# A change to a kernel

A Trainium2 kernel in Tile for eight cores. Each change is traced through the code before it is run; then its result is given, and at the end why.

## The kernel

This version passes the check below. Lines that stand in the diff are not repeated here, as marked.

~~~python
import numpy as np
import concourse.bass as bass
from concourse import mybir
from concourse.libnrt import (
    PhysicalAddress,
    get_dma_mask_from_physical,
    logical_to_physical_core_id,
)
BF = mybir.dt.bfloat16
FP = mybir.dt.float32
FR = mybir.dt.float32r
HF = mybir.dt.float16
AF = mybir.ActivationFunctionType
ALU = mybir.AluOpType
P = 128
NE = 9
def input_shard_spec():
    return {
        "x": (("core_a", "core_b"), "hbm", None),
        "ctx_1024": (("core_a", "core_b"), None, None),
    }
def kernel(tc, ins, outs):
    nc = tc.nc
    out = outs[0].rearrange("b s d -> (b s) d")
    with (
        tc.tile_pool(name="const", bufs=1) as cp,
        tc.tile_pool(name="work", bufs=2) as wp,
        tc.tile_pool(name="ptp", bufs=3) as ptp,
        tc.tile_pool(name="ps_s", bufs=2, space=bass.MemoryType.PSUM) as ps_s,
# ... lines 30 to 330 stand in the diff
~~~

## The check

Each version is built for the chip and then run in the instruction-level simulator with its race detector on. The run must end, and the outputs must be finite and agree with the reference within bounds. A version can fail by a data race, a semaphore race, a deadlock, NaN or inf, wrong values, a read of memory that it has not written, or a refusal by the build. The simulator fills memory that was never written with NaN and refuses most reads of bytes that still belong to an earlier tile. Tile gives a tile its slot at its first write; tiles of one tag take their slots in the order in which the code first writes them, while other ready work may be reordered; a deadlock over slots is found when the kernel is built.

## Change 1, to the kernel above

~~~diff
--- before.py
+++ after.py
@@ -30,301 +30,398 @@
         tc.tile_pool(name="ps_o", bufs=1, space=bass.MemoryType.PSUM) as ps_o,
         tc.tile_pool(name="ps_w", bufs=3, space=bass.MemoryType.PSUM) as ps_w,
     ):
-        def bank(shape, dt=FP):
-            return ps_w.tile(shape, dt, tag="w", name="w")
-        x_sb = cp.tile([P, 2, 256], BF, name="x_sb")
-        nc.scalar.dma_start(out=x_sb[:], in_=ins["x"][0].rearrange("(h p) d -> p h d", p=P))
-        rows = cp.tile([40, P], BF, name="rows")
-        nc.scalar.dma_start(out=rows[0:2, :], in_=ins["L0_xattn_bq"].rearrange("(c p) -> c p", p=P))
-        wT = {}
-        ctxT = cp.tile([P, 2, 1024], BF, name="ctxT")
-        def load_wT(n):
-            t = cp.tile([P, 2, 256], BF, name="wT_" + n)
+        with tc.manual_schedule():
+            body(tc, nc, ins, out, cp, wp, ptp, ps_s, ps_o, ps_w)
+def body(tc, nc, ins, out, cp, wp, ptp, ps_s, ps_o, ps_w):
+    def bank(shape, dt=FP):
+        return ps_w.tile(shape, dt, tag="w", name="w")
+    def const(shape, dt, name):
+        return cp.tile(shape, dt, name=name)
+    row = lambda n: ins[n].rearrange("(a b) -> a b", a=1)
+    half = lambda n: ins[n].rearrange("(c p) d -> p c d", p=P)
+    x_sb = const([P, 2, 256], BF, "x_sb")
+    ctx = const([P, 8, 256], BF, "ctx")
+    wn = {n: const([P, 2, 256], BF, "wn_" + n) for n in ("Wk", "Wq", "Wv", "Wo")}
+    xs = ins["x"][0].rearrange("(h p) d -> p h d", p=P)
+    cs = ins["ctx_1024"][0].rearrange("(k p) d -> p k d", p=P)
+    nc.sync.dma_start(out=x_sb[:, 0, :], in_=xs[:, 0, :])
+    nc.scalar.dma_start(out=wn["Wk"][:], in_=half("L0_xattn_Wk"))
+    nc.sync.dma_start(out=ctx[:, 0:2, :], in_=cs[:, 0:2, :])
+    nc.scalar.dma_start(out=wn["Wq"][:], in_=half("L0_xattn_Wq"))
+    nc.sync.dma_start(out=ctx[:, 2:4, :], in_=cs[:, 2:4, :])
+    nc.sync.dma_start(out=ctx[:, 4:8, :], in_=cs[:, 4:8, :])
+    nc.sync.dma_start(out=wn["Wv"][:], in_=half("L0_xattn_Wv"))
+    nc.sync.dma_start(out=x_sb[:, 1, :], in_=xs[:, 1, :])
+    nc.sync.dma_start(out=wn["Wo"][:], in_=half("L0_xattn_Wo"))
+    nc.scalar.preload_act_table(AF.Exp)
+    ident32 = const([P, P], FP, "ident32")
+    ident = const([P, P], BF, "ident")
+    identh = const([P, P], HF, "identh")
+    hm = const([P, 8], FP, "hm")
+    nc.gpsimd.memset(ident32[:], 1.0)
+    nc.gpsimd.affine_select(out=ident32[:], in_=ident32[:], compare_op=ALU.is_equal, fill=0.0, base=0, pattern=[[-1, P]], channel_multiplier=1)
+    brow = const([P, 3, 256], BF, "brow")
+    nc.vector.memset(brow[:], 0.0)
+    nc.gpsimd.dma_start(out=brow[0:1, 0, :], in_=row("L0_xattn_bq"))
+    nc.gpsimd.dma_start(out=brow[0:1, 1, :], in_=row("L0_xattn_bv"))
+    nc.gpsimd.memset(hm[:], 1.0)
+    nc.gpsimd.affine_select(out=hm[:], in_=hm[:], compare_op=ALU.is_ge, fill=0.0, base=0, pattern=[[-16, 8]], channel_multiplier=1)
+    nc.gpsimd.affine_select(out=hm[:], in_=hm[:], compare_op=ALU.is_ge, fill=0.0, base=15, pattern=[[16, 8]], channel_multiplier=-1)
+    mhalf = const([P, 2], FP, "mhalf")
+    nc.vector.memset(mhalf[:], -0.5)
+    ebase = const([P, 8], FP, "ebase")
+    nc.vector.memset(ebase[:], float(np.e))
+    nc.vector.tensor_copy(ident[:], ident32[:])
+    nc.vector.tensor_copy(identh[:], ident32[:])
+    V = const([P, 8, 16, 17], BF, "V")
+    nc.vector.memset(V[:, :, :, 16:17], 1.0)
+    b1_pad = const([P, 512], BF, "b1_pad")
+    b2_pad = const([P, 256], BF, "b2_pad")
+    nc.vector.memset(b1_pad[:], 0.0)
+    nc.vector.memset(b2_pad[:], 0.0)
+    one0 = lambda n: ident[:, 0:1].to_broadcast([P, n])
+    gts = const([P, 2], BF, "gts")
+    gateb = const([P, 8], BF, "gateb")
+    gatew = const([P, 2, 8], BF, "gatew")
+    w1 = const([P, 2, NE, 512], BF, "w1")
+    w2 = const([P, 2, NE, 256], BF, "w2")
+    nc.sync.dma_start(out=brow[0:1, 2, :], in_=row("L0_xattn_bo"))
+    nc.sync.dma_start(out=gts[:, 0:1], in_=row("g_xattn").to_broadcast([P, 1]))
+    nc.sync.dma_start(out=gts[:, 1:2], in_=row("g_ffn").to_broadcast([P, 1]))
+    nc.sync.dma_start(out=gateb[:], in_=row("L0_ffn_gate_b").to_broadcast([P, 8]))
+    nc.sync.dma_start(out=gatew[:], in_=ins["L0_ffn_gate_w"].rearrange("(c p) e -> p c e", p=P))
+    nc.sync.dma_start(out=b1_pad[0:8, :], in_=ins["L0_ffn_rb1"][:, :])
+    nc.sync.dma_start(out=b1_pad[8:9, :], in_=ins["L0_ffn_sb1"][:, :])
+    nc.sync.dma_start(out=b2_pad[0:8, :], in_=ins["L0_ffn_rb2"][:, :])
+    nc.sync.dma_start(out=b2_pad[8:9, :], in_=ins["L0_ffn_sb2"][:, :])
+    for c in range(2):
+        nc.sync.dma_start(out=w1[:, c, 8, :], in_=ins["L0_ffn_sw1"][0][c * P:(c + 1) * P, :])
+    for c in range(2):
+        nc.sync.dma_start(out=w1[:, c, 0:8, :], in_=ins["L0_ffn_rw1"][:, c * P:(c + 1) * P, :].rearrange("e p f -> p e f"))
+    for c in range(2):
+        nc.sync.dma_start(out=w2[:, c, 8, :], in_=ins["L0_ffn_sw2"][0][c * P:(c + 1) * P, :])
+        nc.sync.dma_start(out=w2[:, c, 0:8, :], in_=ins["L0_ffn_rw2"][:, c * P:(c + 1) * P, :].rearrange("e p f -> p e f"))
+    def norm(src, dst):
+        st = wp.tile([P, 6], FP, tag="st", name="st")
+        mv = wp.tile([P, 2], FP, tag="mv", name="mv")
+        ve = wp.tile([P, 1], FP, tag="ve", name="ve")
+        rs = wp.tile([P, 1], FP, tag="rs", name="rs")
+        nc.vector.bn_stats(st[:], src)
+        nc.vector.bn_aggr(mv[:], st[:])
+        nc.vector.tensor_scalar(ve[:], mv[:, 1:2], 1e-5, None, op0=ALU.add)
+        nc.gpsimd.tensor_tensor(rs[:], ve[:], mhalf[:, 0:1], op=ALU.pow)
+        nc.vector.tensor_scalar(dst, src, mv[:, 0:1], rs[:], op0=ALU.subtract, op1=ALU.mult)
+    wT = {n: const([P, 2, 256], BF, "wT_" + n) for n in ("Wk", "Wq", "Wv")}
+    woR = const([P, 2, 256], FR, "woR")
+    ctxT = const([P, 2, 1024], BF, "ctxT")
+    KT = const([P, 2, 1024], BF, "KT")
+    QT = const([P, 2, 2, P], BF, "QT")
+    QX = const([P, 2, 2, 8, P], BF, "QX")
+    xn = const([P, 2, 256], HF, "xn")
+    xnT = const([P, 2, 2, P], HF, "xnT")
+    def t_weight(n, copy):
+        pt = bank([P, 2, 256], BF)
+        for o in range(2):
             for c in range(2):
-                nc.sync.dma_start_transpose(t[:, c, :], ins["L0_xattn_" + n][:, c * P:(c + 1) * P])
-            wT[n] = t
-        load_wT("Wk")
-        for c in range(2):
-            nc.sync.dma_start_transpose(ctxT[:, c, :], ins["ctx_1024"][0][:, c * P:(c + 1) * P])
-        load_wT("Wq")
-        load_wT("Wv")
-        load_wT("Wo")
-        eye = np.eye(P, dtype=np.float32)
-        hmask = (np.arange(P)[:, None] // 16 == np.arange(8)[None, :]).astype(np.float32)
-        ident_d = nc.inline_tensor(eye, name="ident_f32")
-        hm_d = nc.inline_tensor(hmask, name="hmask_f32")
-        ident = cp.tile([P, P], BF, name="ident")
-        nc.gpsimd.dma_start(out=ident[:], in_=ident_d[:, :])
-        ident32 = cp.tile([P, P], FP, name="ident32")
-        nc.gpsimd.dma_start(out=ident32[:], in_=ident_d[:, :])
-        identh = cp.tile([P, P], HF, name="identh")
-        nc.vector.tensor_copy(identh[:], ident[:])
-        hm = cp.tile([P, 8], FP, name="hm")
-        nc.gpsimd.dma_start(out=hm[:], in_=hm_d[:, :])
-        nc.scalar.dma_start(out=rows[2:4, :], in_=ins["L0_xattn_bv"].rearrange("(c p) -> c p", p=P))
-        nc.scalar.dma_start(out=rows[4:36, :], in_=ins["L0_ffn_rb1"].rearrange("e (c p) -> (e c) p", p=P))
-        nc.scalar.dma_start(out=rows[36:40, :], in_=ins["L0_ffn_sb1"].rearrange("e (c p) -> (e c) p", p=P))
-        gts = cp.tile([P, 2], BF, name="gts")
-        nc.gpsimd.dma_start(out=gts[:, 0:1], in_=ins["g_xattn"].rearrange("(a b) -> a b", a=1).to_broadcast([P, 1]))
-        nc.gpsimd.dma_start(out=gts[:, 1:2], in_=ins["g_ffn"].rearrange("(a b) -> a b", a=1).to_broadcast([P, 1]))
-        gateb = cp.tile([P, 8], BF, name="gateb")
-        nc.gpsimd.dma_start(out=gateb[:], in_=ins["L0_ffn_gate_b"].rearrange("(a b) -> a b", a=1).to_broadcast([P, 8]))
-        gatew = cp.tile([P, 2, 8], BF, name="gatew")
-        nc.gpsimd.dma_start(out=gatew[:], in_=ins["L0_ffn_gate_w"].rearrange("(c p) e -> p c e", p=P))
-        bo_pad = cp.tile([P, 256], BF, name="bo_pad")
-        b2_pad = cp.tile([P, 256], BF, name="b2_pad")
-        nc.vector.memset(bo_pad[:], 0.0)
-        nc.vector.memset(b2_pad[:], 0.0)
-        nc.gpsimd.dma_start(out=bo_pad[0:1, :], in_=ins["L0_xattn_bo"].rearrange("(a b) -> a b", a=1))
-        nc.gpsimd.dma_start(out=b2_pad[0:8, :], in_=ins["L0_ffn_rb2"][:, :])
-        nc.gpsimd.dma_start(out=b2_pad[8:9, :], in_=ins["L0_ffn_sb2"][:, :])
-        w1 = cp.tile([P, 2, NE, 512], BF, name="w1")
-        w2 = cp.tile([P, 2, NE, 256], BF, name="w2")
-        for c in range(2):
-            nc.sync.dma_start(out=w1[:, c, 8, :], in_=ins["L0_ffn_sw1"][0][c * P:(c + 1) * P, :])
-        for c in range(2):
-            nc.sync.dma_start(out=w1[:, c, 0:8, :], in_=ins["L0_ffn_rw1"][:, c * P:(c + 1) * P, :].rearrange("e p f -> p e f"))
-        for c in range(2):
-            nc.sync.dma_start(out=w2[:, c, 8, :], in_=ins["L0_ffn_sw2"][0][c * P:(c + 1) * P, :])
-            nc.sync.dma_start(out=w2[:, c, 0:8, :], in_=ins["L0_ffn_rw2"][:, c * P:(c + 1) * P, :].rearrange("e p f -> p e f"))
-        mhalf = cp.tile([P, 2], FP, name="mhalf")
-        nc.vector.memset(mhalf[:], -0.5)
-        V = cp.tile([P, 8, 16, 17], BF, name="V")
-        nc.vector.memset(V[:, :, :, 16:17], 1.0)
-        onesrow = cp.tile([P, P], BF, name="onesrow")
-        nc.vector.memset(onesrow[:], 0.0)
-        nc.vector.memset(onesrow[0:1, :], 1.0)
-        recv = cp.tile([P, 2, 8, 256], BF, name="recv")
+                nc.tensor.transpose(pt[:, c, o * P:(o + 1) * P], wn[n][:, o, c * P:(c + 1) * P], ident[:])
+        copy(wT[n][:] if n in wT else woR[:], pt[:])
+    def t_ctx(k0, k1, copies):
+        n = (k1 - k0) * P
+        for c in range(2):
+            pt = bank([P, n], BF)
+            for k in range(k0, k1):
+                nc.tensor.transpose(pt[:, (k - k0) * P:(k - k0 + 1) * P], ctx[:, k, c * P:(c + 1) * P], ident[:])
+            copies[c](ctxT[:, c, k0 * P:k1 * P], pt[:])
+    def t_x(h):
+        norm(x_sb[:, h, :], xn[:, h, :])
+    def t_x2(h):
+        pt = bank([P, 2, P], HF)
+        for c in range(2):
+            nc.tensor.transpose(pt[:, c, :], xn[:, h, c * P:(c + 1) * P], identh[:])
+        nc.vector.tensor_copy(xnT[:, h, :, :], pt[:])
+    def proj_k(m, k0, k1, copy):
+        n = (k1 - k0) * P
+        pk = bank([P, n])
+        for c in range(2):
+            nc.tensor.matmul(pk[:], lhsT=wT["Wk"][:, c, m * P:(m + 1) * P], rhs=ctxT[:, c, k0 * P:k1 * P], start=c == 0, stop=c == 1)
+        copy(KT[:, m, k0 * P:k1 * P], pk[:])
+    def proj_q(m, hv):
+        pq = bank([P, P])
+        nc.tensor.matmul(pq[:], lhsT=brow[:, 0, m * P:(m + 1) * P], rhs=one0(P), start=True, stop=False)
+        for c in range(2):
+            nc.tensor.matmul(pq[:], lhsT=wT["Wq"][:, c, m * P:(m + 1) * P], rhs=xnT[:, hv, c, :], start=False, stop=c == 1)
+        nc.vector.tensor_copy(QT[:, m, hv, :], pq[:])
+    def expand_q(m, hv, hs, act=()):
+        for h in hs:
+            if h in act:
+                nc.scalar.activation(QX[:, m, hv, h, :], QT[:, m, hv, :], AF.Copy, scale=hm[:, h:h + 1])
+            else:
+                nc.vector.tensor_scalar(QX[:, m, hv, h, :], QT[:, m, hv, :], hm[:, h:h + 1], None, op0=ALU.mult)
+    def proj_v(k2, copy):
+        pv = bank([P, 2, 256])
+        for i in range(2):
+            kt = 2 * k2 + i
+            nc.tensor.matmul(pv[:, i, :], lhsT=one0(P), rhs=brow[:, 1, :], start=True, stop=False)
+            for c in range(2):
+                nc.tensor.matmul(pv[:, i, :], lhsT=ctxT[:, c, kt * P:(kt + 1) * P], rhs=wT["Wv"][:, c, :], start=False, stop=c == 1)
+        copy(
+            V[:, 2 * k2:2 * k2 + 2, :, 0:16].rearrange("p a h d -> p (a h) d"),
+            pv[:].rearrange("p a (h d) -> p (a h) d", d=16))
+    def order(g):
+        hv, r = divmod(g, 16)
+        m, r = divmod(r, 8)
+        ktp, hq = divmod(r, 2)
+        return hv, m, ktp, hq
+    Sb, Pb, Ob = {}, {}, {}
+    def score(g):
+        hv, m, ktp, hq = order(g)
+        S = Sb[g] = ps_s.tile([P, 2, 4, P], FP, tag="S", name="S")
+        for i in range(2):
+            kt = 2 * ktp + i
+            nc.tensor.matmul(S[:, i, :, :], lhsT=KT[:, m, kt * P:(kt + 1) * P], rhs=QX[:, m, hv, 4 * hq:4 * hq + 4, :], start=True, stop=True)
+    def expo(g):
+        Pb[g] = ptp.tile([P, 2, 4, P], BF, tag="pt", name="pt")
+        nc.scalar.activation(Pb[g][:], Sb.pop(g)[:], AF.Exp, scale=0.25)
+    def pv(g):
+        hv, m, ktp, hq = order(g)
+        if g % 16 == 0:
+            Ob[hv] = ps_o.tile([P, 16, 17], FP, tag="O", name="O")
+        O, pt = Ob[hv], Pb.pop(g)
+        for i in range(2):
+            kt = 2 * ktp + i
+            for h in range(4):
+                head = m * 8 + hq * 4 + h
+                first = g % 16 == 0 and i == 0 and h == 0
+                nc.tensor.matmul(O[:, head, :], lhsT=pt[:, i, h, :], rhs=V[:, kt, head, :], start=first, stop=kt == 7, skip_group_check=True)
+    tg = const([P, 2], FP, "tg")
+    D = [dict() for _ in range(2)]
+    dv_copy = nc.vector.tensor_copy
+    ac_copy = nc.scalar.copy
+    def out_a(hv):
+        O = Ob[hv]
+        rc = wp.tile([P, 16], FP, tag="rc", name="rc")
+        nc.vector.reciprocal(rc[:], O[:, :, 16])
+        at = D[hv]["at"] = wp.tile([P, 16, 16], FP, tag="at", name="at")
+        nc.vector.tensor_tensor(at[:], O[:, :, 0:16], rc[:].unsqueeze(2).to_broadcast([P, 16, 16]), op=ALU.mult)
+    def out_b(hv):
+        pa = bank([P, 2, P])
+        for c in range(2):
+            nc.tensor.transpose(pa[:, c, :], D[hv]["at"][:, 8 * c:8 * c + 8, :].rearrange("p h d -> p (h d)"), ident32[:])
+        aT = D[hv]["aT"] = wp.tile([P, 2, P], FR, tag="aT", name="aT")
+        (ac_copy if hv else dv_copy)(aT[:], pa[:])
+    def out_c(hv):
+        po = bank([P, 256])
+        nc.tensor.matmul(po[:], lhsT=one0(P), rhs=brow[:, 2, :], start=True, stop=False)
+        for c in range(2):
+            nc.tensor.matmul(po[:], lhsT=D[hv]["aT"][:, c, :], rhs=woR[:, c, :], start=False, stop=c == 1)
+        x1 = D[hv]["x1"] = wp.tile([P, 256], FP, tag="x1", name="x1")
+        nc.vector.scalar_tensor_tensor(x1[:], po[:], tg[:, 0:1], x_sb[:, hv, :], op0=ALU.mult, op1=ALU.add)
+        xn2 = D[hv]["xn2"] = wp.tile([P, 256], HF, tag="xn2", name="xn2")
+        norm(x1[:], xn2[:])
+    def out_d(hv):
+        px = bank([P, 2, P], HF)
+        for c in range(2):
+            nc.tensor.transpose(px[:, c, :], D[hv]["xn2"][:, c * P:(c + 1) * P], identh[:])
+        xT = D[hv]["xT"] = wp.tile([P, 2, P], HF, tag="xT", name="xT")
+        (ac_copy if hv else dv_copy)(xT[:], px[:])
+    def gate_a(hv):
+        xT = D[hv]["xT"]
+        pg = bank([P, 8])
+        for c in range(2):
+            nc.tensor.matmul(pg[:], lhsT=xT[:, c, :], rhs=gatew[:, c, :], start=c == 0, stop=c == 1)
+        lg = wp.tile([P, 8], FP, tag="lg", name="lg")
+        nc.vector.tensor_tensor(lg[:], pg[:], gateb[:], op=ALU.add)
+        m8 = wp.tile([P, 8], FP, tag="m8", name="m8")
+        nc.vector.max(m8[:], lg[:])
+        ld = wp.tile([P, 8], FP, tag="ld", name="ld")
+        nc.vector.tensor_scalar(ld[:], lg[:], m8[:, 0:1], None, op0=ALU.subtract)
+        ex = wp.tile([P, 8], FP, tag="ex", name="ex")
+        nc.gpsimd.tensor_tensor(ex[:], ebase[:], ld[:], op=ALU.pow)
+        mk = wp.tile([P, 8], FP, tag="mk", name="mk")
+        nc.vector.tensor_scalar(mk[:], lg[:], m8[:, 1:2], None, op0=ALU.is_ge)
+        D[hv].update(ex=ex, mk=mk)
+    def gate_b(hv):
+        ex, mk = D[hv]["ex"], D[hv]["mk"]
+        sm = wp.tile([P, 1], FP, tag="sm", name="sm")
+        nc.vector.tensor_reduce(sm[:], ex[:], axis=mybir.AxisListType.X, op=ALU.add)
+        rm = wp.tile([P, 1], FP, tag="rm", name="rm")
+        nc.vector.reciprocal(rm[:], sm[:])
+        cw = cws[hv]
+        nc.vector.scalar_tensor_tensor(cw[:, 0:8], ex[:], rm[:], mk[:], op0=ALU.mult, op1=ALU.mult)
+        cwB = D[hv]["cwB"] = wp.tile([P, 8, P], BF, tag="cwB", name="cwB")
+        for q in range(2):
+            pb = bank([P, 4, P])
+            for e in range(4):
+                nc.tensor.matmul(pb[:, e, :], lhsT=cw[:, 4 * q + e:4 * q + e + 1].to_broadcast([P, P]), rhs=ident[:], start=True, stop=True)
+            (ac_copy if hv else dv_copy)(cwB[:, 4 * q:4 * q + 4, :], pb[:])
+        pw = bank([NE, P], BF)
+        nc.tensor.transpose(pw[:], cw[:], ident[:])
+        nc.vector.tensor_copy(cwT[hv][0:NE, :], pw[:])
+    cws = [const([P, NE], BF, "cw%d" % i) for i in range(2)]
+    cwT = [const([P, P], BF, "cwT%d" % i) for i in range(2)]
+    H = [const([P, NE, 2, P], BF, "H%d" % i) for i in range(2)]
+    yo = [const([P, 256], BF, "yo%d" % i) for i in range(2)]
+    def bias1(ab, e):
+        for f in range(4):
+            nc.tensor.matmul(ab[:, f, :], lhsT=b1_pad[:, f * P:(f + 1) * P], rhs=ident[:, e:e + 1].to_broadcast([P, P]), start=f == 0, stop=False, skip_group_check=True)
+    def up(ab, e, hv):
+        for f in range(4):
+            for c in range(2):
+                nc.tensor.matmul(ab[:, f, :], lhsT=w1[:, c, e, f * P:(f + 1) * P], rhs=D[hv]["xT"][:, c, :], start=False, stop=c == 1, skip_group_check=True)
+    def act(ab, es, hv, silu):
+        n = len(es)
+        sg = wp.tile([P, n, 2, P], BF, tag="sg%d" % n, name="sg")
+        if silu:
+            nc.scalar.activation(sg[:], ab[:, :, 0:2, :], AF.Silu)
+        else:
+            th = wp.tile([P, n, 2, P], BF, tag="th%d" % n, name="th")
+            nc.scalar.activation(th[:], ab[:, :, 0:2, :], AF.Tanh, scale=0.5)
+            nc.gpsimd.tensor_scalar(sg[:], th[:], 0.5, 0.5, op0=ALU.mult, op1=ALU.add)
+        for i, e in enumerate(es):
+            if e < 8:
+                cb = D[hv]["cwB"][:, e:e + 1, :].to_broadcast([P, 2, P])
+                nc.vector.tensor_tensor(sg[:, i], sg[:, i], cb, op=ALU.mult)
+        if not silu:
+            ss = wp.tile([P, n, 2, P], BF, tag="ss%d" % n, name="ss")
+            nc.vector.tensor_tensor(ss[:], ab[:, :, 0:2, :], sg[:], op=ALU.mult)
+            sg = ss
+        e0 = es[0]
+        nc.vector.tensor_tensor(H[hv][:, e0:e0 + n], ab[:, :, 2:4, :], sg[:], op=ALU.mult)
+    def expert(e, hv, silu):
+        ab = bank([P, 1, 4, P])
+        bias1(ab[:, 0], e)
+        up(ab[:, 0], e, hv)
+        act(ab, [e], hv, silu)
+    def down(hv, es, y, last):
+        for e in es:
+            for f in range(2):
+                nc.tensor.matmul(y[:], lhsT=H[hv][:, e, f, :], rhs=w2[:, f, e, :], start=False, stop=last and e == es[-1] and f == 1)
+    def down_start(hv):
+        y = D[hv]["y"] = bank([P, 256])
+        nc.tensor.matmul(y[:], lhsT=cwT[hv][:], rhs=b2_pad[:], start=True, stop=False)
+        return y
+    def finish(hv):
+        nc.vector.scalar_tensor_tensor(yo[hv][:], D[hv]["y"][:], tg[:, 1:2], D[hv]["x1"][:], op0=ALU.mult, op1=ALU.add)
+    t_weight("Wk", ac_copy)
+    t_x(0)
+    t_ctx(0, 2, (ac_copy, dv_copy))
+    t_weight("Wq", ac_copy)
+    proj_k(0, 0, 2, ac_copy)
+    t_x2(0)
+    proj_q(0, 0)
+    expand_q(0, 0, range(4), act=(2, 3))
+    score(0)
+    t_ctx(2, 4, (dv_copy, dv_copy))
+    t_weight("Wv", dv_copy)
+    expand_q(0, 0, range(4, 8))
+    score(1)
+    proj_k(0, 2, 4, dv_copy)
+    proj_v(0, dv_copy)
+    recv = const([P, 2, 8, 256], BF, "recv")
+    fill = {g: [] for g in range(32)}
+    add = lambda g, f, *a, **k: fill[g].append(lambda: f(*a, **k))
+    add(0, t_ctx, 4, 8, (dv_copy, dv_copy))
+    add(1, proj_k, 0, 4, 8, dv_copy)
+    add(1, proj_v, 1, dv_copy)
+    add(2, proj_k, 1, 0, 4, dv_copy)
+    add(3, proj_q, 1, 0)
+    add(3, expand_q, 1, 0, range(4))
+    add(3, proj_v, 2, dv_copy)
+    add(4, expand_q, 1, 0, range(4, 8))
+    add(5, proj_v, 3, dv_copy)
+    add(6, proj_k, 1, 4, 8, dv_copy)
+    add(7, t_x, 1)
+    add(8, t_x2, 1)
+    add(9, proj_q, 0, 1)
+    add(9, expand_q, 0, 1, range(4))
+    add(10, expand_q, 0, 1, range(4, 8))
+    add(11, proj_q, 1, 1)
+    add(11, expand_q, 1, 1, range(4))
+    add(12, expand_q, 1, 1, range(4, 8))
+    add(12, lambda: nc.scalar.activation(tg[:], gts[:], AF.Tanh))
+    add(13, t_weight, "Wo", dv_copy)
+    def late_consts():
         nc.gpsimd.memset(recv[:], 0.0)
-        tg = cp.tile([P, 2], FP, name="tg")
-        nc.scalar.activation(tg[:], gts[:], AF.Tanh)
-        def norm_stats(src, pool, n):
-            st = pool.tile([P, n, 6], FP, tag="st%d" % n, name="st")
-            mv = pool.tile([P, n, 2], FP, tag="mv%d" % n, name="mv")
-            ve = pool.tile([P, n], FP, tag="ve%d" % n, name="ve")
-            rs = pool.tile([P, n], FP, tag="rs%d" % n, name="rs")
-            for i in range(n):
-                nc.vector.bn_stats(st[:, i, :], src[:, i, :])
-                nc.vector.bn_aggr(mv[:, i, :], st[:, i, :])
-            nc.vector.tensor_scalar(ve[:], mv[:, :, 1], 1e-5, None, op0=ALU.add)
-            nc.gpsimd.tensor_tensor(rs[:], ve[:], mhalf[:, 0:n], op=ALU.pow)
-            return mv, rs
-        mv, rs = norm_stats(x_sb, wp, 2)
-        xn = cp.tile([P, 2, 256], HF, name="xn")
-        for i in range(2):
-            nc.vector.tensor_scalar(xn[:, i, :], x_sb[:, i, :], mv[:, i, 0:1], rs[:, i:i + 1], op0=ALU.subtract, op1=ALU.mult)
-        xnT = cp.tile([P, 2, 256], HF, name="xnT")
-        pt = bank([P, 2, 256], HF)
-        for i in range(2):
-            for c in range(2):
-                nc.tensor.transpose(pt[:, c, i * P:(i + 1) * P], xn[:, i, c * P:(c + 1) * P], identh[:])
-        nc.vector.tensor_copy(xnT[:], pt[:])
-        bT = cp.tile([P, 40], FP, name="bT")
-        ptb = bank([P, 40], BF)
-        nc.tensor.transpose(ptb[:], rows[:], ident[0:40, 0:40])
-        nc.vector.tensor_copy(bT[:], ptb[:])
-        b1 = bT[:, 4:40].rearrange("p (e c) -> p e c", c=4)
-        hb1 = cp.tile([P, NE, 4], FP, name="hb1")
-        nc.vector.tensor_scalar(hb1[:], b1, 0.5, None, op0=ALU.mult)
-        KT = cp.tile([P, 2, 1024], BF, name="KT")
-        QT = cp.tile([P, 2, 256], BF, name="QT")
-        QX = cp.tile([P, 2, 2, 8, P], BF, name="QX")
-        def proj_k(m, act):
-            for hh in range(2):
-                pk = bank([P, 512])
-                for c in range(2):
-                    nc.tensor.matmul(pk[:], lhsT=wT["Wk"][:, c, m * P:(m + 1) * P], rhs=ctxT[:, c, hh * 512:(hh + 1) * 512], start=c == 0, stop=c == 1)
-                if act:
-                    nc.scalar.copy(KT[:, m, hh * 512:(hh + 1) * 512], pk[:])
+        for hv in range(2):
+            nc.gpsimd.memset(cwT[hv][:], 0.0)
+            nc.gpsimd.memset(cws[hv][:, 8:9], 1.0)
+            D[hv]["cw"] = None
+    add(8, late_consts)
+    add(15, out_a, 0)
+    add(16, out_b, 0)
+    add(17, out_c, 0)
+    add(19, out_d, 0)
+    add(20, gate_a, 0)
+    add(21, expert, 8, 0, False)
+    add(22, gate_b, 0)
+    for g, e in ((24, 0), (26, 1), (28, 2), (30, 3)):
+        add(g, expert, e, 0, False)
+    for g in range(32):
+        expo(g)
+        if g + 2 < 32:
+            score(g + 2)
+        pv(g)
+        for f in fill[g]:
+            f()
+    nc.scalar.preload_act_table(AF.Silu)
+    out_a(1)
+    expert(4, 0, True)
+    out_b(1)
+    expert(5, 0, True)
+    out_c(1)
+    expert(6, 0, True)
+    expert(7, 0, True)
+    pair = {}
+    for k, es in enumerate(((0, 1), (2, 3))):
+        pair[k] = ps_s.tile([P, 2, 4, P], FP, tag="S", name="ab2")
+        for i, e in enumerate(es):
+            bias1(pair[k][:, i], e)
+    out_d(1)
+    gate_a(1)
+    y0 = down_start(0)
+    ab8 = bank([P, 1, 4, P])
+    bias1(ab8[:, 0], 8)
+    up(ab8[:, 0], 8, 1)
+    act(ab8, [8], 1, True)
+    up(pair[0][:, 0], 0, 1)
+    up(pair[0][:, 1], 1, 1)
+    gate_b(1)
+    act(pair[0], [0, 1], 1, True)
+    up(pair[1][:, 0], 2, 1)
+    up(pair[1][:, 1], 3, 1)
+    act(pair[1], [2, 3], 1, True)
+    down(0, [8, 0, 1, 2, 3, 4, 5, 6, 7], y0, True)
+    finish(0)
+    for k, es in ((2, (4, 5)), (3, (6, 7))):
+        pair[k] = ps_s.tile([P, 2, 4, P], FP, tag="S", name="ab2")
+        for i, e in enumerate(es):
+            bias1(pair[k][:, i], e)
+            up(pair[k][:, i], e, 1)
+        act(pair[k], list(es), 1, True)
+    y1 = down_start(1)
+    down(1, [8, 0, 1, 2, 3, 4, 5, 6, 7], y1, True)
+    finish(1)
+    groups = [list(range(8))]
+    with tc.collective(replica_groups=groups, shared_outs=[recv[:]], sems=2) as cc:
+        for arm in tc.SwitchCoreId([mybir.EngineType.Pool]):
+            rank = arm.logical % 8
+            base = arm.logical - rank
+            root = logical_to_physical_core_id(base, arm.node_id_4)
+            pa = PhysicalAddress.from_phys(root, node_id=arm.node_id_4)
+            if not rank:
+                cc.wait_entry_barrier(synchronizes=[recv[:]])
+            for hv in range(2):
+                if rank:
+                    cc.remote_dma(
+                        recv[:, hv, rank, :], yo[hv][:],
+                        remote_sem=cc.sems[hv], pid=pa.pnc, routing_id=pa.rid,
+                        dma_engine_mask=get_dma_mask_from_physical(int(arm) % 128, root))
                 else:
-                    nc.vector.tensor_copy(KT[:, m, hh * 512:(hh + 1) * 512], pk[:])
-        def proj_q(m):
-            pq = bank([P, 256])
-            for c in range(2):
-                nc.tensor.matmul(pq[:], lhsT=wT["Wq"][:, c, m * P:(m + 1) * P], rhs=xnT[:, c, :], start=c == 0, stop=c == 1)
-            nc.vector.tensor_scalar(QT[:, m, :], pq[:], bT[:, m:m + 1], None, op0=ALU.add)
-        def expand_q(m, hv):
-            for h in range(8):
-                nc.vector.tensor_scalar(QX[:, m, hv, h, :], QT[:, m, hv * P:(hv + 1) * P], hm[:, h:h + 1], None, op0=ALU.mult)
-        def proj_v(k2):
-            pv = bank([P, 2, 256])
-            for i in range(2):
-                kt = 2 * k2 + i
-                for c in range(2):
-                    nc.tensor.matmul(pv[:, i, :], lhsT=ctxT[:, c, kt * P:(kt + 1) * P], rhs=wT["Wv"][:, c, :], start=c == 0, stop=c == 1)
-            nc.vector.tensor_copy(
-                V[:, 2 * k2:2 * k2 + 2, :, 0:16].rearrange("p a h d -> p (a h) d"),
-                pv[:].rearrange("p a (h d) -> p (a h) d", d=16))
-        xb = cp.tile([P, 2, 256], FP, name="xb")
-        woR = cp.tile([P, 2, 256], FR, name="woR")
-        def fold_bias():
-            nc.vector.tensor_copy(woR[:], wT["Wo"][:])
-            bvb = cp.tile([P, 2, P], BF, name="bvb")
-            for c in range(2):
-                nc.vector.tensor_copy(bvb[:, c, :], bT[:, 2 + c:3 + c].to_broadcast([P, P]))
-            pc = bank([P, 256])
-            for c in range(2):
-                nc.tensor.matmul(pc[:], lhsT=bvb[:, c, :], rhs=wT["Wo"][:, c, :], start=c == 0, stop=False)
-            nc.tensor.matmul(pc[:], lhsT=onesrow[:], rhs=bo_pad[:], start=False, stop=True)
-            for i in range(2):
-                nc.vector.scalar_tensor_tensor(xb[:, i, :], pc[:], tg[:, 0:1], x_sb[:, i, :], op0=ALU.mult, op1=ALU.add)
-        def group(hv, m, hq, ktp, O):
-            S = ps_s.tile([P, 2, 4, P], FP, tag="S", name="S")
-            for i in range(2):
-                kt = 2 * ktp + i
-                nc.tensor.matmul(S[:, i, :, :], lhsT=KT[:, m, kt * P:(kt + 1) * P], rhs=QX[:, m, hv, 4 * hq:4 * hq + 4, :], start=True, stop=True)
-            pt_ = ptp.tile([P, 2, 4, P], BF, tag="pt", name="pt")
-            nc.scalar.activation(pt_[:], S[:], AF.Exp, scale=0.25)
-            for i in range(2):
-                kt = 2 * ktp + i
-                for h in range(4):
-                    head = m * 8 + hq * 4 + h
-                    first = m == 0 and hq == 0 and kt == 0 and h == 0
-                    nc.tensor.matmul(O[:, head, :], lhsT=pt_[:, i, h, :], rhs=V[:, kt, head, :], start=first, stop=kt == 7, skip_group_check=True)
-        def attn_out(hv, O):
-            rc = wp.tile([P, 16], FP, tag="rc", name="rc")
-            nc.vector.reciprocal(rc[:], O[:, :, 16])
-            at = wp.tile([P, 16, 16], FP, tag="at", name="at")
-            nc.vector.tensor_tensor(at[:], O[:, :, 0:16], rc[:].unsqueeze(2).to_broadcast([P, 16, 16]), op=ALU.mult)
-            pa = bank([P, 2, P])
-            for c in range(2):
-                nc.tensor.transpose(pa[:, c, :], at[:, 8 * c:8 * c + 8, :].rearrange("p h d -> p (h d)"), ident32[:])
-            aT = wp.tile([P, 2, P], FR, tag="aT", name="aT")
-            nc.vector.tensor_copy(aT[:], pa[:])
-            po = bank([P, 256])
-            for c in range(2):
-                nc.tensor.matmul(po[:], lhsT=aT[:, c, :], rhs=woR[:, c, :], start=c == 0, stop=c == 1)
-            x1 = wp.tile([P, 1, 256], FP, tag="x1", name="x1")
-            nc.vector.scalar_tensor_tensor(x1[:, 0, :], po[:], tg[:, 0:1], xb[:, hv, :], op0=ALU.mult, op1=ALU.add)
-            mv2, rs2 = norm_stats(x1, wp, 1)
-            xn2 = wp.tile([P, 256], HF, tag="xn2", name="xn2")
-            nc.vector.tensor_scalar(xn2[:], x1[:, 0, :], mv2[:, 0, 0:1], rs2[:, 0:1], op0=ALU.subtract, op1=ALU.mult)
-            px = bank([P, 2, P], HF)
-            for c in range(2):
-                nc.tensor.transpose(px[:, c, :], xn2[:, c * P:(c + 1) * P], identh[:])
-            xT = wp.tile([P, 2, P], HF, tag="xT", name="xT")
-            nc.vector.tensor_copy(xT[:], px[:])
-            return x1, xT
-        def gate(xT):
-            pg = bank([P, 8])
-            for c in range(2):
-                nc.tensor.matmul(pg[:], lhsT=xT[:, c, :], rhs=gatew[:, c, :], start=c == 0, stop=c == 1)
-            lg = wp.tile([P, 8], FP, tag="lg", name="lg")
-            nc.vector.tensor_tensor(lg[:], pg[:], gateb[:], op=ALU.add)
-            m8 = wp.tile([P, 8], FP, tag="m8", name="m8")
-            nc.vector.max(m8[:], lg[:])
-            nm = wp.tile([P, 1], FP, tag="nm", name="nm")
-            nc.vector.tensor_scalar(nm[:], m8[:, 0:1], -1.0, None, op0=ALU.mult)
-            ex = wp.tile([P, 8], FP, tag="ex", name="ex")
-            sm = wp.tile([P, 1], FP, tag="sm", name="sm")
-            nc.scalar.activation(ex[:], lg[:], AF.Exp, bias=nm[:], accum_out=sm[:])
-            rm = wp.tile([P, 1], FP, tag="rm", name="rm")
-            nc.vector.reciprocal(rm[:], sm[:])
-            mk = wp.tile([P, 8], FP, tag="mk", name="mk")
-            nc.vector.tensor_scalar(mk[:], lg[:], m8[:, 1:2], rm[:], op0=ALU.is_ge, op1=ALU.mult)
-            cw = wp.tile([P, NE], BF, tag="cw", name="cw")
-            nc.vector.memset(cw[:, 8:9], 1.0)
-            nc.vector.tensor_tensor(cw[:, 0:8], mk[:], ex[:], op=ALU.mult)
-            pb = bank([P, 4, P])
-            pb2 = bank([P, 4, P])
-            cwB = wp.tile([P, 8, P], BF, tag="cwB", name="cwB")
-            for e in range(8):
-                t = pb if e < 4 else pb2
-                nc.tensor.matmul(t[:, e % 4, :], lhsT=cw[:, e:e + 1].to_broadcast([P, P]), rhs=ident[:], start=True, stop=True)
-            nc.vector.tensor_copy(cwB[:, 0:4, :], pb[:])
-            nc.vector.tensor_copy(cwB[:, 4:8, :], pb2[:])
-            cwT = wp.tile([P, P], BF, tag="cwT", name="cwT")
-            nc.vector.memset(cwT[:], 0.0)
-            pw = bank([NE, P], BF)
-            nc.tensor.transpose(pw[:], cw[:], ident[:])
-            nc.vector.tensor_copy(cwT[0:NE, :], pw[:])
-            return cwB, cwT
-        def ffn(hv, x1, xT, cwB, cwT, silu):
-            H = wp.tile([P, NE, 2, P], BF, tag="H", name="H")
-            for e in [8, 0, 1, 2, 3, 4, 5, 6, 7]:
-                ab = bank([P, 4, P])
-                for f in range(4):
-                    for c in range(2):
-                        nc.tensor.matmul(ab[:, f, :], lhsT=w1[:, c, e, f * P:(f + 1) * P], rhs=xT[:, c, :], start=c == 0, stop=c == 1)
-                sg = wp.tile([P, 2, P], BF, tag="sg", name="sg")
-                if silu:
-                    for f in range(2):
-                        nc.scalar.activation(sg[:, f, :], ab[:, f, :], AF.Silu, bias=b1[:, e, f:f + 1])
-                else:
-                    th = wp.tile([P, 2, P], BF, tag="th", name="th")
-                    for f in range(2):
-                        nc.scalar.activation(th[:, f, :], ab[:, f, :], AF.Tanh, bias=hb1[:, e, f:f + 1], scale=0.5)
-                    nc.gpsimd.tensor_scalar(sg[:], th[:], 0.5, 0.5, op0=ALU.mult, op1=ALU.add)
-                if e < 8:
-                    sw = wp.tile([P, 2, P], BF, tag="sw", name="sw")
-                    nc.gpsimd.tensor_tensor(sw[:], sg[:], cwB[:, e:e + 1, :].to_broadcast([P, 2, P]), op=ALU.mult)
-                else:
-                    sw = sg
-                if not silu:
-                    ss = wp.tile([P, 2, P], BF, tag="ss", name="ss")
-                    for f in range(2):
-                        nc.vector.scalar_tensor_tensor(ss[:, f, :], ab[:, f, :], b1[:, e, f:f + 1], sw[:, f, :], op0=ALU.add, op1=ALU.mult)
-                    sw = ss
-                for f in range(2):
-                    nc.vector.scalar_tensor_tensor(H[:, e, f, :], ab[:, 2 + f, :], b1[:, e, 2 + f:3 + f], sw[:, f, :], op0=ALU.add, op1=ALU.mult)
-            y = bank([P, 256])
-            nc.tensor.matmul(y[:], lhsT=cwT[:], rhs=b2_pad[:], start=True, stop=False)
-            for e in [8, 0, 1, 2, 3, 4, 5, 6, 7]:
-                for f in range(2):
-                    nc.tensor.matmul(y[:], lhsT=H[:, e, f, :], rhs=w2[:, f, e, :], start=False, stop=e == 7 and f == 1)
-            yo = cp.tile([P, 256], BF, name="yo%d" % hv)
-            nc.vector.scalar_tensor_tensor(yo[:], y[:], tg[:, 1:2], x1[:, 0, :], op0=ALU.mult, op1=ALU.add)
-            return yo
-        proj_k(0, True)
-        proj_q(0)
-        expand_q(0, 0)
-        state = {}
-        yo = {}
-        for hv in range(2):
-            O = ps_o.tile([P, 16, 17], FP, tag="O", name="O")
-            for m in range(2):
-                for hq in range(2):
-                    for ktp in range(4):
-                        if hv == 0 and m == 0 and hq == 0:
-                            proj_v(ktp)
-                        group(hv, m, hq, ktp, O)
-                        if hv == 0 and m == 0 and hq == 1:
-                            if ktp == 0:
-                                proj_k(1, False)
-                            if ktp == 1:
-                                proj_q(1)
-                            if ktp == 2:
-                                expand_q(1, 0)
-                        if hv == 0 and m == 1 and hq == 0 and ktp < 2:
-                            expand_q(ktp, 1)
-                        if hv == 0 and m == 1 and hq == 1 and ktp == 0:
-                            fold_bias()
-            x1, xT = attn_out(hv, O)
-            cwB, cwT = gate(xT)
-            if hv == 1:
-                nc.scalar.preload_act_table(AF.Silu)
-            yo[hv] = ffn(hv, x1, xT, cwB, cwT, hv == 1)
-        groups = [list(range(8))]
-        with tc.collective(replica_groups=groups, shared_outs=[recv[:]], sems=2) as cc:
-            for arm in tc.SwitchCoreId([mybir.EngineType.Pool]):
-                rank = arm.logical % 8
-                base = arm.logical - rank
-                root = logical_to_physical_core_id(base, arm.node_id_4)
-                pa = PhysicalAddress.from_phys(root, node_id=arm.node_id_4)
-                if not rank:
-                    cc.wait_entry_barrier(synchronizes=[recv[:]])
-                for hv in range(2):
-                    if rank:
-                        cc.remote_dma(
-                            recv[:, hv, rank, :], yo[hv][:],
-                            remote_sem=cc.sems[hv], pid=pa.pnc, routing_id=pa.rid,
-                            dma_engine_mask=get_dma_mask_from_physical(int(arm) % 128, root))
-                    else:
-                        total = sum(
-                            bin(get_dma_mask_from_physical(logical_to_physical_core_id(base + r, arm.node_id_4), root)).count("1")
-                            for r in range(1, 8))
-                        cc.wait_inc(cc.sems[hv], total, acquire=[recv[:]])
-        ov = out.rearrange("(r h p) d -> h p r d", r=8, h=2)
-        for hv in range(2):
-            nc.sync.dma_start(out=ov[hv][:, 0, :], in_=yo[hv][:])
-            nc.sync.dma_start(out=ov[hv][:, 1:8, :], in_=recv[:, hv, 1:8, :])
+                    total = sum(
+                        bin(get_dma_mask_from_physical(logical_to_physical_core_id(base + r, arm.node_id_4), root)).count("1")
+                        for r in range(1, 8))
+                    cc.wait_inc(cc.sems[hv], total, acquire=[recv[:]])
+    ov = out.rearrange("(r h p) d -> h p r d", r=8, h=2)
+    for hv in range(2):
+        nc.sync.dma_start(out=ov[hv][:, 0, :], in_=yo[hv][:])
+        nc.sync.dma_start(out=ov[hv][:, 1:8, :], in_=recv[:, hv, 1:8, :])
~~~

### Trace

1. Hunk by hunk (one large hunk).
 - Everything moves into `body` under `tc.manual_schedule()`.
 - Transposing DMAs become plain loads (`ctx`, `wn`) plus PE transposes in tag "w".
 - `ident32` and `hm` are built by `affine_select` instead of inline tensors.
 - Biases enter as matmul rows (`brow`, `b1_pad`, `b2_pad`), replacing `rows`, `bT` and `fold_bias`.
 - Attention becomes `score`/`expo`/`pv`, with a `fill` table over 32 groups.
 - The gate's exponential moves to a Pool `pow`.
 - The FFN is split into `bias1`, `up`, `act` and `down`. The tail uses tag "S" tiles as `pair`.
 - The collective keeps its form, with `yo` and `recv` as constants.

2. PSUM space. `ps_s` holds 2 × [2,4,128] fp32, which is 2 × 4096 B or 4 banks. `ps_o` holds 16·17·4 = 1088 B, one bank. `ps_w` holds 3 banks. The sum is 8, exactly the PSUM page's bank count. The largest "w" tile is `[P, 1, 4, P]` fp32, 2048 B. Every matmul output stays in one bank: `S[:, i, :, :]` and `pair[k][:, i]` are 2 KiB each. SBUF growth is only a few KiB, with `w1` at 18 KiB the largest tile.

3. Constants. `ident32` keeps 1.0 where p − j equals 0. `hm` keeps it where p − 16h ≥ 0 and 15 − p + 16h ≥ 0, so h = p // 16, matching the old mask. Does the helper `const` make all tiles share one tag in a one-slot pool? The passing code already made four live weights through one variable `t` with `name="wT_" + n`, so the given name separates them. All `const` names differ.

4. Transposes. `wn[p,o,d] = W[o*128+p, d]`, and `pt[:, c, o*P:...]` receives the transpose of `wn[n][:, o, c*P:...]`. This gives W[o*128+p, c*128+d'], the layout the transposing DMA produced. `t_ctx(4, 8)` uses 512 bf16 columns, 1 KiB, with k − k0 running 0..3. Each transpose writes 128 aligned contiguous bf16 elements, so the PSUM page's pairing rule does no harm. "Wo" is absent from `wT`, so it is copied into `woR`.

5. Bias rows. `one0(n)` broadcasts column 0 of `ident`, which is nonzero only on partition 0. `proj_q` thus adds bq[m*128+i], `proj_v` adds bv along columns and `out_c` adds bo. `brow` is zeroed whole, so K rows 1..127 are finite. Since V now carries bv and the division uses column 16, which is 1.0, bv survives normalisation exactly once. The old `xb` fold gave the same sum.

6. Accumulation bits in `bias1`. f=0 has `start=True`, which clears the bank. f=1..3 have `start=False`, find clear bits and overwrite. `up` then adds everywhere. The rhs `ident[:, e:e+1]` picks row e of `b1_pad`: row 8 is sb1, and rows 9..127 are zero. In `pair`, `pair[k][:, i]` is its own bank, so the second `bias1` cannot clear the first.
 For O, `first` occurs at g = 0 and g = 16 only. Other heads find clear bits and overwrite at kt=0, then add to kt=7. No second start reaches that bank.

7. Does a read precede its writer in the new attention order? order(0) = (0,0,0,0), order(9) = (0,1,0,1), order(31) = (1,1,3,1).
 - `score(2)` needs KT columns 256..511; the prologue's `proj_k(0, 2, 4)` writes them.
 - `score(4)` runs at g=2 and needs 512..1023; `fill[1]` wrote them.
 - `score(8)` at g=6 needs m=1 KT (g=2) and QX heads 0-3 (g=3). `score(9)` at g=7 needs heads 4-7 (g=4). `score(12)` at g=10 needs m=1 columns 512 up (g=6).
 - `score(16)` and `score(17)` at g=14 and 15 need hv=1 QX (g=9, 10). `score(24)` at g=22 needs g=11.
 - `pv(2)` needs V tiles 2-3 (g=1), `pv(4)` needs 4-5 (g=3), `pv(6)` needs 6-7 (g=5).
 - `tg` (g=12) and `woR` (g=13) precede `out_c(0)` at g=17. `late_consts` (g=8) precedes `gate_b(0)` at g=22.

8. Slots of S, pt and O. S holds groups 0 and 1 before the loop. At each trip `expo(g)` reads one before `score(g+2)` writes its successor. pt has three slots and one or two live. O[1] is first written in `pv(16)`, while `out_a(0)`, the last reader of O[0], stands at `fill[15]`. No wait points forward.
 `pair[0]` and `pair[1]` take S slots after `expo(30)` and `expo(31)`. `pair[2]` needs `act(pair[0]...)`, already written above it.

9. Slots of "w" under a fixed order. The long-lived tile is `y0`, written before `ab8` and read until `down(0, ...)` and `finish(0)`. Between them come `ab8`, two `pb` and `pw`. `ab8` has its last reader in `act(ab8, [8], 1, True)` before `gate_b(1)`; each `pb` is copied before the next is needed. At most two are live at once, so a free slot exists if slots come from a free pool. Strict rotation would put the second `pb` on `y0`'s slot and block it ahead of `down(0, ...)`. Tile's allocator works from a free pool, so this closes, with some remaining risk.

10. Work-pool tiles with two buffers. `x1`, `xT`, `cwB`, `at`, `aT`, `ex` and `mk` have one tile per hv, two in all. The `norm` temporaries are consumed before `norm` returns. `sg1` tiles die at the H write, or in the tanh form already at the multiply into `ss`. `x1` of hv 0 lives to `finish(0)` and hv 1 takes the second slot.

11. Gate and FFN values. ex = e^(lg − max) by `pow` on Pool, all in SBUF, base positive and exponent ≤ 0: finite. `sm` sums all eight, and cw = ex · (1/sm) · mk equals the old product. `cwB` is ready before any routed expert of its hv: g=22 against g=24, and `gate_b(1)` before `act(pair[0]...)`. Expert 8 runs earlier but skips the multiply with `if e < 8`.
 The tanh form gives sigmoid(x), with bias already in `ab`. The ops reading `ab` have one PSUM input. No Pool instruction touches PSUM. H 0..8 are all written before each `down`.

12. Operand legality. `activation(..., AF.Copy, scale=hm[:, h:h+1])` is a per-partition scale, which the ScalarE page allows. `ac_copy` writes FR from fp32 PSUM. `out_c` mixes bf16 and FR matmuls in one fp32 group, each with matching operand types. Several loads moved from Pool to sync; were they casts? The DMA page says casts need Pool. Weights and `x`, bq, bv, rb1 and sb1 already went into bf16 tiles through hardware queues, so their source is bf16. The dtypes of the gate, bo and rb2 inputs are not printed; nothing shows them different.

13. Collective. `recv` is zeroed at g=8 on Pool, long before `wait_entry_barrier(synchronizes=[recv[:]])`. The remote sends read `yo[hv]`, written by `finish`. The counts in `wait_inc` are unchanged. The transposing DMAs, a hazard beside remote writes, are gone.

14. Weighing. No certain fault was met. The riskiest new access is the second `pb` bank in `gate_b(1)` while `y0` is held; `act(ab8, [8], 1, True)` ahead of it frees the slot. Behind it stand a possible build refusal over an unseen input dtype, and control flow under the manual schedule. The forecast is a pass.

Verdict before the run: it passes the check (chance of passing: 79 in 100).

### Result

The version passed the check.

## Why change 1 passed

A near version produced NaN or inf:

~~~text
concourse.bass_interp.WorkerFailure: Worker process crashed during simulation: 1 (exit code 1), 2 (exit code 1), 3 (exit code 1), 4 (exit code 1), 5 (exit code 1), 6 (exit code 1), 7 (exit code 1), 8 (exit code 1)
Worker 1 raised bass_rust.NonfiniteError: w_770 has 128 nan elements, 11.11111111111111%
(The other workers' errors are in this exception's `raised`, and on stderr.)
~~~

From that version to this one:

~~~diff
--- before.py
+++ after.py
@@ -247,5 +247,5 @@
         rm = wp.tile([P, 1], FP, tag="rm", name="rm")
         nc.vector.reciprocal(rm[:], sm[:])
-        cw = D[hv]["cw"] = wp.tile([P, NE], BF, tag="cw", name="cw")
+        cw = cws[hv]
         nc.vector.scalar_tensor_tensor(cw[:, 0:8], ex[:], rm[:], mk[:], op0=ALU.mult, op1=ALU.mult)
         cwB = D[hv]["cwB"] = wp.tile([P, 8, P], BF, tag="cwB", name="cwB")
@@ -258,4 +258,5 @@
         nc.tensor.transpose(pw[:], cw[:], ident[:])
         nc.vector.tensor_copy(cwT[hv][0:NE, :], pw[:])
+    cws = [const([P, NE], BF, "cw%d" % i) for i in range(2)]
     cwT = [const([P, P], BF, "cwT%d" % i) for i in range(2)]
     H = [const([P, NE, 2, P], BF, "H%d" % i) for i in range(2)]
@@ -344,4 +345,5 @@
         for hv in range(2):
             nc.gpsimd.memset(cwT[hv][:], 0.0)
+            nc.gpsimd.memset(cws[hv][:, 8:9], 1.0)
             D[hv]["cw"] = None
     add(8, late_consts)
~~~

The place most easily broken is column 8 of the gate weights, the shared expert's 1.0. `gate_b` writes only `cw[:, 0:8]`, yet `nc.tensor.transpose(pw[:], cw[:], ident[:])` reads all nine columns.

Here `cw = cws[hv]` is a constant tile. `late_consts`, placed by `add(8, late_consts)`, runs `nc.gpsimd.memset(cws[hv][:, 8:9], 1.0)` for both halves, before `gate_b(0)` at g=22 and before `gate_b(1)`.

The near version took a fresh `wp.tile([P, NE], ...)` and, as the differing lines show, had no write to column 8. The message says `w_770` has 128 NaN, 11.11%. `bank` names its tiles "w", and `pw` is `[NE, P]`, 9 × 128 = 1152 elements; 128 of them is one ninth, one row. The message does not name the instruction, but no other `bank` tile has 1152 elements, and row 8 is the transpose of the only column left unwritten. The `pb` matmuls use columns 0 to 7 only, so they stay clean.

Without the memset, that row would stand in `pw` as NaN, and the copy of `pw` into `cwT` reads it. In the kernel before the change, `nc.vector.memset(cw[:, 8:9], 1.0)` inside `gate` protected the column. The deciding rule is the check's: memory never written holds NaN.

On a chip. No chip run of this version is shown, and a pass in the simulator leaves that open.

The trace in hindsight. Step 7 overstates one range: `score(4)` has ktp = 2 and reads KT columns 512..767, not 512..1023, and `fill[1]` writes them all the same. The nearest to the real risk is step 7, which notes that `late_consts` (g=8) precedes `gate_b(0)` at g=22. It does not say what is written there, and step 11 checks only the eight routed weights, so column 8 is never traced. Step 14 names the second `pb` bank instead as the riskiest access.

Step 12's open input dtypes, left out of the print, and step 9's slot doubt are settled as far as build and simulator go. Step 3 inferred from the passing code's `wT_` tiles that names separate the constant tiles, and the result agrees with it.

To carry over. When a tile's initialisation is moved out of the function that fills the rest of it, check that every column read by a whole-tile transpose still has a writer under that tile's new name, ahead of the first read.
